# Placement of the TensorE three-way bf16 split of the last one-hot table among the one-hot lookup rounds, with the PSUM banks and semaphores it shares with the pair units

A Trainium2 kernel in raw Bass, reviewed for correctness before it was run.

## The reference

~~~python
import numpy as np
import jax
import jax.numpy as jnp
def _softmax(x, axis=-1):
    return jax.nn.softmax(x, axis=axis)
def _gelu(x):
    return jax.nn.gelu(x, approximate=True)
def _silu(x):
    return jax.nn.silu(x)
def _sigmoid(x):
    return jax.nn.sigmoid(x)
def _layernorm(x, axis=-1, eps=1e-05):
    m = jnp.mean(x, axis=axis, keepdims=True)
    v = jnp.var(x, axis=axis, keepdims=True)
    return (x - m) / jnp.sqrt(v + eps)
def _scatter_add(tgt, idx, src, axis=0):
    return tgt.at[idx].add(src)
def _segment_sum(src, seg, n):
    return jax.ops.segment_sum(src, seg, n)
kernel_name = 'mk_dlrm_tower_d1_rec_r8_ed173d'
def setup_inputs(seed: int=0):
    np.random.seed(seed)
    _w = jnp.asarray
    def _rec_inputs():
        import jax
        import jax.numpy as jnp
        _tk = jax.random.key(seed)
        dense_ctx = jax.random.normal(jax.random.fold_in(_tk, 190), (512, 16), jnp.float32)
        ids = jnp.stack([jax.random.randint(jax.random.fold_in(_tk, 200 + f), (512,), 0, v, jnp.int32) for f, v in enumerate([12500, 1000, 12500, 1000, 12500, 1000, 1250, 12500, 1250, 1000, 1250, 125000, 12500, 1250, 125000, 12500, 12500, 1000, 1250, 1000, 12500, 1000, 12500, 1000, 1000, 1250, 12500, 1250, 1250, 1000, 125000, 125000, 12500, 12500, 1250, 125000, 125000, 1250, 1000, 1250])], axis=1)
        tbl_0 = 0.05 * jax.random.normal(jax.random.fold_in(_tk, 500 + 0), (12500, 32), jnp.float32)
        tbl_1 = 0.05 * jax.random.normal(jax.random.fold_in(_tk, 500 + 1), (1000, 32), jnp.float32)
        tbl_2 = 0.05 * jax.random.normal(jax.random.fold_in(_tk, 500 + 2), (12500, 32), jnp.float32)
        tbl_3 = 0.05 * jax.random.normal(jax.random.fold_in(_tk, 500 + 3), (1000, 32), jnp.float32)
        tbl_4 = 0.05 * jax.random.normal(jax.random.fold_in(_tk, 500 + 4), (12500, 32), jnp.float32)
        tbl_5 = 0.05 * jax.random.normal(jax.random.fold_in(_tk, 500 + 5), (1000, 32), jnp.float32)
        tbl_6 = 0.05 * jax.random.normal(jax.random.fold_in(_tk, 500 + 6), (1250, 32), jnp.float32)
        tbl_7 = 0.05 * jax.random.normal(jax.random.fold_in(_tk, 500 + 7), (12500, 32), jnp.float32)
        tbl_8 = 0.05 * jax.random.normal(jax.random.fold_in(_tk, 500 + 8), (1250, 32), jnp.float32)
        tbl_9 = 0.05 * jax.random.normal(jax.random.fold_in(_tk, 500 + 9), (1000, 32), jnp.float32)
        tbl_10 = 0.05 * jax.random.normal(jax.random.fold_in(_tk, 500 + 10), (1250, 32), jnp.float32)
        tbl_11 = 0.05 * jax.random.normal(jax.random.fold_in(_tk, 500 + 11), (125000, 32), jnp.float32)
        tbl_12 = 0.05 * jax.random.normal(jax.random.fold_in(_tk, 500 + 12), (12500, 32), jnp.float32)
        tbl_13 = 0.05 * jax.random.normal(jax.random.fold_in(_tk, 500 + 13), (1250, 32), jnp.float32)
        tbl_14 = 0.05 * jax.random.normal(jax.random.fold_in(_tk, 500 + 14), (125000, 32), jnp.float32)
        tbl_15 = 0.05 * jax.random.normal(jax.random.fold_in(_tk, 500 + 15), (12500, 32), jnp.float32)
        tbl_16 = 0.05 * jax.random.normal(jax.random.fold_in(_tk, 500 + 16), (12500, 32), jnp.float32)
        tbl_17 = 0.05 * jax.random.normal(jax.random.fold_in(_tk, 500 + 17), (1000, 32), jnp.float32)
        tbl_18 = 0.05 * jax.random.normal(jax.random.fold_in(_tk, 500 + 18), (1250, 32), jnp.float32)
        tbl_19 = 0.05 * jax.random.normal(jax.random.fold_in(_tk, 500 + 19), (1000, 32), jnp.float32)
        tbl_20 = 0.05 * jax.random.normal(jax.random.fold_in(_tk, 500 + 20), (12500, 32), jnp.float32)
        tbl_21 = 0.05 * jax.random.normal(jax.random.fold_in(_tk, 500 + 21), (1000, 32), jnp.float32)
        tbl_22 = 0.05 * jax.random.normal(jax.random.fold_in(_tk, 500 + 22), (12500, 32), jnp.float32)
        tbl_23 = 0.05 * jax.random.normal(jax.random.fold_in(_tk, 500 + 23), (1000, 32), jnp.float32)
        tbl_24 = 0.05 * jax.random.normal(jax.random.fold_in(_tk, 500 + 24), (1000, 32), jnp.float32)
        tbl_25 = 0.05 * jax.random.normal(jax.random.fold_in(_tk, 500 + 25), (1250, 32), jnp.float32)
        tbl_26 = 0.05 * jax.random.normal(jax.random.fold_in(_tk, 500 + 26), (12500, 32), jnp.float32)
        tbl_27 = 0.05 * jax.random.normal(jax.random.fold_in(_tk, 500 + 27), (1250, 32), jnp.float32)
        tbl_28 = 0.05 * jax.random.normal(jax.random.fold_in(_tk, 500 + 28), (1250, 32), jnp.float32)
        tbl_29 = 0.05 * jax.random.normal(jax.random.fold_in(_tk, 500 + 29), (1000, 32), jnp.float32)
        tbl_30 = 0.05 * jax.random.normal(jax.random.fold_in(_tk, 500 + 30), (125000, 32), jnp.float32)
        tbl_31 = 0.05 * jax.random.normal(jax.random.fold_in(_tk, 500 + 31), (125000, 32), jnp.float32)
        tbl_32 = 0.05 * jax.random.normal(jax.random.fold_in(_tk, 500 + 32), (12500, 32), jnp.float32)
        tbl_33 = 0.05 * jax.random.normal(jax.random.fold_in(_tk, 500 + 33), (12500, 32), jnp.float32)
        tbl_34 = 0.05 * jax.random.normal(jax.random.fold_in(_tk, 500 + 34), (1250, 32), jnp.float32)
        tbl_35 = 0.05 * jax.random.normal(jax.random.fold_in(_tk, 500 + 35), (125000, 32), jnp.float32)
        tbl_36 = 0.05 * jax.random.normal(jax.random.fold_in(_tk, 500 + 36), (125000, 32), jnp.float32)
        tbl_37 = 0.05 * jax.random.normal(jax.random.fold_in(_tk, 500 + 37), (1250, 32), jnp.float32)
        tbl_38 = 0.05 * jax.random.normal(jax.random.fold_in(_tk, 500 + 38), (1000, 32), jnp.float32)
        tbl_39 = 0.05 * jax.random.normal(jax.random.fold_in(_tk, 500 + 39), (1250, 32), jnp.float32)
        _rk = jax.random.fold_in(_tk, 7)
        W_top1 = 0.0354441 * jax.random.normal(jax.random.fold_in(_tk, 801), (796, 512), jnp.float32)
        W_top2 = 0.0441942 * jax.random.normal(jax.random.fold_in(_tk, 802), (512, 256), jnp.float32)
        W_top3 = 0.0625 * jax.random.normal(jax.random.fold_in(_tk, 803), (256, 1), jnp.float32)
        b_top1 = jnp.zeros((512,), jnp.float32)
        b_top2 = jnp.zeros((256,), jnp.float32)
        return (dense_ctx, ids, tbl_0, tbl_1, tbl_2, tbl_3, tbl_4, tbl_5, tbl_6, tbl_7, tbl_8, tbl_9, tbl_10, tbl_11, tbl_12, tbl_13, tbl_14, tbl_15, tbl_16, tbl_17, tbl_18, tbl_19, tbl_20, tbl_21, tbl_22, tbl_23, tbl_24, tbl_25, tbl_26, tbl_27, tbl_28, tbl_29, tbl_30, tbl_31, tbl_32, tbl_33, tbl_34, tbl_35, tbl_36, tbl_37, tbl_38, tbl_39, W_top1, b_top1, W_top2, b_top2, W_top3)
    dense_ctx, ids, tbl_0, tbl_1, tbl_2, tbl_3, tbl_4, tbl_5, tbl_6, tbl_7, tbl_8, tbl_9, tbl_10, tbl_11, tbl_12, tbl_13, tbl_14, tbl_15, tbl_16, tbl_17, tbl_18, tbl_19, tbl_20, tbl_21, tbl_22, tbl_23, tbl_24, tbl_25, tbl_26, tbl_27, tbl_28, tbl_29, tbl_30, tbl_31, tbl_32, tbl_33, tbl_34, tbl_35, tbl_36, tbl_37, tbl_38, tbl_39, W_top1, b_top1, W_top2, b_top2, W_top3 = _rec_inputs()
    def _L0_rec_setup():
        import jax, jax.numpy as jnp
        import numpy as np
        NUM_FIELDS = 40
        EMBED_DIM = 32
        BATCH = 512
        NUM_PAIRS = NUM_FIELDS * (NUM_FIELDS - 1) // 2
        key = jax.random.key(seed)
        k1, k2 = jax.random.split(key)
        inputs = jax.random.normal(k1, (BATCH, NUM_FIELDS, EMBED_DIM), dtype=jnp.float32)
        std = (2.0 / (EMBED_DIM + EMBED_DIM)) ** 0.5
        bilinear_matrices = jax.random.normal(k2, (NUM_PAIRS, EMBED_DIM, EMBED_DIM), dtype=jnp.float32) * std
        return {'inputs': inputs, 'bilinear_matrices': bilinear_matrices}
    _L0_rec_all = _L0_rec_setup()
    _L0_rec_in = {k: v for k, v in _L0_rec_all.items() if k in ('bilinear_matrices',)}
    del _L0_rec_all
    return {'dense_ctx': dense_ctx, 'ids': ids, 'tbl_0': tbl_0, 'tbl_1': tbl_1, 'tbl_2': tbl_2, 'tbl_3': tbl_3, 'tbl_4': tbl_4, 'tbl_5': tbl_5, 'tbl_6': tbl_6, 'tbl_7': tbl_7, 'tbl_8': tbl_8, 'tbl_9': tbl_9, 'tbl_10': tbl_10, 'tbl_11': tbl_11, 'tbl_12': tbl_12, 'tbl_13': tbl_13, 'tbl_14': tbl_14, 'tbl_15': tbl_15, 'tbl_16': tbl_16, 'tbl_17': tbl_17, 'tbl_18': tbl_18, 'tbl_19': tbl_19, 'tbl_20': tbl_20, 'tbl_21': tbl_21, 'tbl_22': tbl_22, 'tbl_23': tbl_23, 'tbl_24': tbl_24, 'tbl_25': tbl_25, 'tbl_26': tbl_26, 'tbl_27': tbl_27, 'tbl_28': tbl_28, 'tbl_29': tbl_29, 'tbl_30': tbl_30, 'tbl_31': tbl_31, 'tbl_32': tbl_32, 'tbl_33': tbl_33, 'tbl_34': tbl_34, 'tbl_35': tbl_35, 'tbl_36': tbl_36, 'tbl_37': tbl_37, 'tbl_38': tbl_38, 'tbl_39': tbl_39, 'W_top1': W_top1, 'b_top1': b_top1, 'W_top2': W_top2, 'b_top2': b_top2, 'W_top3': W_top3, 'L0_rec_bilinear_matrices': _L0_rec_in['bilinear_matrices']}
def reference(dense_ctx, ids, tbl_0, tbl_1, tbl_2, tbl_3, tbl_4, tbl_5, tbl_6, tbl_7, tbl_8, tbl_9, tbl_10, tbl_11, tbl_12, tbl_13, tbl_14, tbl_15, tbl_16, tbl_17, tbl_18, tbl_19, tbl_20, tbl_21, tbl_22, tbl_23, tbl_24, tbl_25, tbl_26, tbl_27, tbl_28, tbl_29, tbl_30, tbl_31, tbl_32, tbl_33, tbl_34, tbl_35, tbl_36, tbl_37, tbl_38, tbl_39, W_top1, b_top1, W_top2, b_top2, W_top3, L0_rec_bilinear_matrices):
    import jax
    import jax.numpy as jnp
    def _L0_rec_ref(inputs, bilinear_matrices):
        import jax, jax.numpy as jnp
        import numpy as np
        NUM_FIELDS = 40
        EMBED_DIM = 32
        BATCH = 512
        NUM_PAIRS = NUM_FIELDS * (NUM_FIELDS - 1) // 2
        num_fields = inputs.shape[1]
        iidx, jidx = jnp.triu_indices(num_fields, k=1)
        xi = inputs[:, iidx, :]
        xj = inputs[:, jidx, :]
        out = jnp.einsum('bpd,pde,bpe->bp', xi, bilinear_matrices, xj)
        return out
    e = jnp.stack([tbl_0[ids[:, 0]], tbl_1[ids[:, 1]], tbl_2[ids[:, 2]], tbl_3[ids[:, 3]], tbl_4[ids[:, 4]], tbl_5[ids[:, 5]], tbl_6[ids[:, 6]], tbl_7[ids[:, 7]], tbl_8[ids[:, 8]], tbl_9[ids[:, 9]], tbl_10[ids[:, 10]], tbl_11[ids[:, 11]], tbl_12[ids[:, 12]], tbl_13[ids[:, 13]], tbl_14[ids[:, 14]], tbl_15[ids[:, 15]], tbl_16[ids[:, 16]], tbl_17[ids[:, 17]], tbl_18[ids[:, 18]], tbl_19[ids[:, 19]], tbl_20[ids[:, 20]], tbl_21[ids[:, 21]], tbl_22[ids[:, 22]], tbl_23[ids[:, 23]], tbl_24[ids[:, 24]], tbl_25[ids[:, 25]], tbl_26[ids[:, 26]], tbl_27[ids[:, 27]], tbl_28[ids[:, 28]], tbl_29[ids[:, 29]], tbl_30[ids[:, 30]], tbl_31[ids[:, 31]], tbl_32[ids[:, 32]], tbl_33[ids[:, 33]], tbl_34[ids[:, 34]], tbl_35[ids[:, 35]], tbl_36[ids[:, 36]], tbl_37[ids[:, 37]], tbl_38[ids[:, 38]], tbl_39[ids[:, 39]]], axis=1)
    z = _L0_rec_ref(e, L0_rec_bilinear_matrices)
    z = z.reshape(z.shape[0], -1)
    h = jnp.concatenate([z, dense_ctx], axis=1)
    h = jnp.maximum(h @ W_top1 + b_top1, 0.0)
    h = jnp.maximum(h @ W_top2 + b_top2, 0.0)
    y = h @ W_top3
    return y
_drawn_inputs = setup_inputs
def setup_inputs(seed=0):
    import zlib
    import numpy as np
    out = dict(_drawn_inputs(seed))
    spreads = {'b_top1': (0.0, 0.1), 'b_top2': (0.0, 0.1)}
    factors = {'tbl_0': 3.545,
     'tbl_1': 3.496,
     'tbl_2': 3.452,
     'tbl_3': 2.998,
     'tbl_4': 3.186,
     'tbl_5': 3.057,
     'tbl_6': 3.445,
     'tbl_7': 3.457,
     'tbl_8': 2.914,
     'tbl_9': 3.097,
     'tbl_10': 3.108,
     'tbl_11': 3.366,
     'tbl_12': 2.848,
     'tbl_13': 3.184,
     'tbl_14': 3.05,
     'tbl_15': 3.273,
     'tbl_16': 3.224,
     'tbl_17': 3.118,
     'tbl_18': 3.545,
     'tbl_19': 3.353,
     'tbl_20': 2.893,
     'tbl_21': 3.4,
     'tbl_22': 3.086,
     'tbl_23': 3.026,
     'tbl_24': 3.35,
     'tbl_25': 3.405,
     'tbl_26': 3.024,
     'tbl_27': 3.334,
     'tbl_28': 3.02,
     'tbl_29': 3.127,
     'tbl_30': 3.025,
     'tbl_31': 2.921,
     'tbl_32': 3.287,
     'tbl_33': 3.074,
     'tbl_34': 3.175,
     'tbl_35': 3.076,
     'tbl_36': 3.409,
     'tbl_37': 3.197,
     'tbl_38': 3.402,
     'tbl_39': 3.211}
    for name, (base, spread) in spreads.items():
        noise = np.random.default_rng([zlib.crc32(name.encode()), seed]).standard_normal(out[name].shape)
        drawn = base * np.exp(spread * noise) if base else spread * noise
        out[name] = jnp.asarray(drawn.astype(out[name].dtype))
    for name, factor in factors.items():
        out[name] = (out[name] * factor).astype(out[name].dtype)
    return out
~~~

## The kernel before

This version passed the check below.

~~~python
from contextlib import ExitStack
import numpy as np
import concourse.bass as bass
from concourse import mybir
F32 = mybir.dt.float32
I32 = mybir.dt.int32
I16 = mybir.dt.int16
BF16 = mybir.dt.bfloat16
ALU = mybir.AluOpType
ACT = mybir.ActivationFunctionType
P = 128
BATCH, FIELDS, DIM, DENSE = 512, 40, 32, 16
BT = BATCH // P
G = P // DIM
GROUPS = FIELDS // G
COUPLES = GROUPS // 2
UNITS = GROUPS * GROUPS // 2
PER_BLOCK = DIM // G
BLOCKS = -(-UNITS // PER_BLOCK)
N1, N2 = 512, 256
M1, M2 = N1 // P, N2 // P
FIELD = [
    [1, 3, 5, 9], [17, 19, 21, 23], [0, 2, 4, 7], [6, 8, 10, 13], [12, 15, 16, 20],
    [18, 25, 27, 28], [22, 26, 32, 33], [11, 14, 30, 31], [35, 36, 24, 29], [38, 34, 37, 39],
]
HOT_POS = [0, 1, 3, 5]
HOT_ROWS = [8, 8, 10, 10]
HOTS = len(HOT_POS)
MAX_ROWS = max(HOT_ROWS)
ROUND = [(o, r) for o in range(HOTS) for r in range(HOT_ROWS[o])]
GATHER_POS = [t for t in range(GROUPS) if t not in HOT_POS]
GATHERS = len(GATHER_POS)
CHUNKS = BATCH // DIM
UNIT = []
for c in range(COUPLES):
    UNIT += [(t, u) for t in (2 * c, 2 * c + 1) for u in range(2 * c)] + [(2 * c, 2 * c), (2 * c + 1, 2 * c + 1)]
UNIT[0:4] = UNIT[2:4] + UNIT[0:2]
INNER_PLACE = [0, 1, 3, 2]
MIX_RING = 2
MIX = [(0, 0, P, True), (0, 0, DIM, False), (1, 0, 2 * DIM, False), (1, 2 * DIM, P, True),
       (2, 0, P, False), (2, 3 * DIM, P, True)]
Y_SLOTS = 3
PROD_UNITS = 4
LAG = 2
WARM = 24
FILL = 4
SPLIT_FILL = 7
SPLIT_WAIT = [1, 2]
HOT_RING = 4
BY_SCALAR = {5: 0, 9: 0, 14: 8, 20: 16}
ONES_RING = 3
TENSOR_SPLIT = [2, 3]
SPANS = [(o, c, min(c + BATCH, G * HOT_ROWS[o] * DIM)) for o in TENSOR_SPLIT
         for c in range(0, G * HOT_ROWS[o] * DIM, BATCH)]
SPLIT_STEP = [(n, stage) for o in TENSOR_SPLIT for stage in range(2) for n in range(len(SPANS)) if SPANS[n][0] == o]
SPLIT_BEFORE = [8] * 3 + [12] * 3 + [16] * 3 + [20] * 3
MAT_CHUNKS = [2, 2, 4, 4, 6, 6, 8, 8, 10]
MAT0 = [sum(MAT_CHUNKS[:c]) for c in range(len(MAT_CHUNKS) + 1)]
SEL_COLS = DIM - G
PARTS = [(0, 3), (3, 5)]
LATE_BLOCK = PARTS[-1][1]
L1_STEP = [(i, m, b) for i in range(len(PARTS)) for m in range(M1) for b in range(*PARTS[i])]
LATE_SLOT = [(2 * UNITS - 3 + n) % Y_SLOTS for n in range(Y_SLOTS)]
LATE_BANK = [2 * LATE_SLOT[0], 2 * LATE_SLOT[0] + 1, 2 * LATE_SLOT[1], 2 * LATE_SLOT[1] + 1]
LATE_READ = [2 * UNITS - 2, 2 * UNITS - 2, 2 * UNITS - 1, 2 * UNITS - 1]
L2_BANK = [2 * LATE_SLOT[2], 2 * LATE_SLOT[2] + 1]
def first_unit(t):
    return min(k for k in range(UNITS) if UNIT[k][0] == t)
AFTER = {
    "fill": [0, 0, 0, 6],
    "hot": [-1, -1, -1, -1, -1, -1, -1, -1, -1, -1, -1, -1, -1, -1, -1, -1, -1, -1, -1, -1, -1, -1, -1, -1, -1, -1, 0,
        1, 1, 4, 6, 6, 6, 6, 6, 7],
    "l1": [18, 24, 26, 27, 28, 28, 31, 32, 33, 34, 36, 37, 41, 41, 43, 44, 46, 47, 48, 49],
    "turn": [0, 8, 18, 24, 32, 38],
    "mix": [-1, -1, -1, -1, -1, -1, -1, -1, -1, -1, -1, -1, -1, -1, -1, 0, 0, 1, 2, 2, 3, 3, 3, 5, 7, 7, 7, 9, 9, 11,
        12, 13, 14, 14, 14, 14, 18, 20, 25, 25, 25, 26, 26, 26, 26, 28, 29, 32, 34, 34, 35, 35, 36, 36, 36, 37, 38,
        42, 43, 45],
}
def last_unit(b):
    return min((b + 1) * PER_BLOCK, UNITS) - 1
def schedule():
    steps = []
    for k in range(-1, UNITS + LAG):
        if 0 <= k < UNITS:
            steps.append(("unit", k))
        if k >= LAG:
            steps.append(("sum", k - LAG))
            b, r = divmod(k - LAG, PER_BLOCK)
            if k - LAG == last_unit(b):
                steps.append(("z", b))
        for what in ("fill", "hot", "l1", "mix"):
            for n in [n for n, after in enumerate(AFTER[what]) if after == k]:
                if what == "hot":
                    steps += [("split", i) for i, before in enumerate(SPLIT_BEFORE) if before == n]
                steps.append((what, n))
    return steps
def vector_schedule():
    early = [j for j, after in enumerate(AFTER["hot"]) if after < 0]
    steps = [("hot", j) for j in early]
    for k in range(UNITS):
        steps += [("turn", g) for g, before in enumerate(AFTER["turn"]) if before == k]
        if k == 0:
            first = [("hot", j) for j, after in enumerate(AFTER["hot"]) if after == 0]
            steps += first[:1] + [("unit", 0)] + first[1:]
            continue
        steps += [("hot", j) for j, after in enumerate(AFTER["hot"]) if after == k]
        steps.append(("unit", k))
        steps += [("join", (i - 1) * M1 + m) for (i, m, b), after in zip(L1_STEP, AFTER["l1"])
                  if after == k and i > 0 and b == PARTS[i][1] - 1]
    return steps
def ones_count(k, by_scalar):
    return len([j for j in range(k + 1) if (j in BY_SCALAR) == by_scalar])
def picked(o):
    return sum(HOT_ROWS[:o + 1]) - 1
def ends_bank(what, k):
    if what == "l1":
        return L1_STEP[k][2] == PARTS[L1_STEP[k][0]][1] - 1
    return what == "hot" and k in [picked(o) for o in range(HOTS)]
def bass_dlrm_tower(nc, ids, rows, hot_ids, numbers, negatives, signs, hot_tables, dense, mats, w1, b1, w2, b2, w3, select, dense_sel, out):
    steps = schedule()
    fills = [s for s in steps if ends_bank(*s)]
    def read_by_vector(what, k):
        return what == "l1" and L1_STEP[k][0] > 0
    def bank_free(engine, what, k):
        before = fills[:fills.index((what, k))]
        if before and read_by_vector(*before[-1]):
            engine.wait_ge(joined, len([s for s in before if read_by_vector(*s)]))
        elif before:
            engine.wait_ge(t_out, len([s for s in before if not read_by_vector(*s)]))
    def x_there(engine, t):
        if t in HOT_POS:
            fill = fills.index(("hot", picked(HOT_POS.index(t))))
            engine.wait_ge(t_out, len([s for s in fills[:fill + 1] if not read_by_vector(*s)]))
        else:
            engine.wait_ge(turned, GATHER_POS.index(t) + 1)
    vector_split = [o for o in range(HOTS) if o not in TENSOR_SPLIT]
    split_end = {o: max(i for i, (n, stage) in enumerate(SPLIT_STEP) if SPANS[n][0] == o) + 1 for o in TENSOR_SPLIT}
    vector_rounds = [j for j in range(len(ROUND)) if j not in BY_SCALAR]
    scalar_rounds = [j for j in range(len(ROUND)) if j in BY_SCALAR]
    def mix_slot(g, s):
        return GROUPS + 3 * (g % (2 * MIX_RING)) + s if s < G - 1 else g ^ 1
    with ExitStack() as ctx:
        def sb(name, shape, dt=F32):
            return ctx.enter_context(nc.sbuf_tensor(name, shape, dt))
        def ps(name, shape, dt=F32):
            return ctx.enter_context(nc.psum_tensor(name, shape, dt))
        def sem(name):
            return ctx.enter_context(nc.semaphore(name))
        ids_sb = sb("ids_sb", [P, 2, GATHERS * CHUNKS], I32)
        row = sb("row", [P, GATHERS * CHUNKS], I32)
        x_rows = sb("x_rows", [P, GATHERS, CHUNKS, DIM])
        xt = sb("xt", [P, GROUPS + 3 * 2 * MIX_RING, BATCH])
        m_sb = sb("m_sb", [P, UNITS, P])
        prod = sb("prod", [P, PROD_UNITS, G, BATCH])
        z_t = sb("z_t", [P, BLOCKS, BATCH])
        y = sb("y", [P, BT])
        w2_sb = sb("w2_sb", [P, M1, N2])
        w3_sb = sb("w3_sb", [P, M2])
        b1_sb = sb("b1_sb", [P, M1])
        b2_sb = sb("b2_sb", [P, M2])
        sel = sb("sel", [P, SEL_COLS + DIM])
        dense_sb = sb("dense_sb", [DENSE, BATCH])
        dense_to = sb("dense_to", [DENSE, G, DIM])
        hot_id = sb("hot_id", [P, HOTS, G * BATCH], I16)
        number = sb("number", [P, HOTS, MAX_ROWS])
        negative = sb("negative", [P, len(BY_SCALAR) + 1])
        hot = sb("hot", [P, HOT_RING, G, BATCH], BF16)
        table = sb("table", [P, HOTS, G, MAX_ROWS * DIM])
        pieces = sb("pieces", [P, len(TENSOR_SPLIT), 2, G * MAX_ROWS * DIM], BF16)
        unity = sb("unity", [P, 2, P])
        layer_cols = hot_id[:].rearrange("p o c -> p (o c)").bitcast(F32)
        h1 = layer_cols[:, 0:M1 * BATCH].rearrange("p (m b) -> p m b", m=M1)
        h2 = layer_cols[:, M1 * BATCH:(M1 + M2) * BATCH].rearrange("p (c b) -> p c b", c=M2)
        weight_cols = table[:].rearrange("p o f c -> p (o f c)")
        w1_sb = weight_cols[:, 0:BLOCKS * N1].rearrange("p (b n) -> p b n", b=BLOCKS)
        def ones(j):
            if j in BY_SCALAR:
                n = 2 * (scalar_rounds.index(j) % ONES_RING)
                return z_t[:, 1 + n:3 + n, :].rearrange("p b c -> p (b c)").bitcast(BF16).rearrange(
                    "p (f c) -> p f c", f=G)
            return hot[:, vector_rounds.index(j) % HOT_RING, :, :]
        def whole(o):
            return table[:, o, :, 0:HOT_ROWS[o] * DIM]
        def rest(o):
            place = prod[:, 1 + vector_split.index(o), 0:2, :].rearrange("p s b -> p (s b)")
            return place[:, 0:G * HOT_ROWS[o] * DIM].rearrange("p (f c) -> p f c", f=G)
        def low(o):
            place = prod[:, 1 + vector_split.index(o), 3, :].bitcast(BF16)
            return place[:, 0:G * HOT_ROWS[o] * DIM].rearrange("p (f c) -> p f c", f=G)
        def piece(o, n):
            return pieces[:, TENSOR_SPLIT.index(o), n, 0:G * HOT_ROWS[o] * DIM]
        def upper(words):
            return words.bitcast(BF16).rearrange("p f (c two) -> p f c two", two=2)[:, :, :, 1]
        y_ps = ps("y_ps", [P, 2 * Y_SLOTS, BATCH])
        z_ps = ps("z_ps", [P, BATCH])
        t_ps = ps("t_ps", [P, BATCH])
        ids_in = sem("ids_in")
        cleared = sem("cleared")
        ones_half = sem("ones_half")
        ones_done = sem("ones_done")
        row_done = sem("row_done")
        number_in = sem("number_in")
        negative_in = sem("negative_in")
        hot_id_in = [sem(f"hot_id_in{o}") for o in range(HOTS)]
        table_in = [sem(f"table_in{o}") for o in range(HOTS)]
        sel_in = sem("sel_in")
        dense_in = sem("dense_in")
        w1_in = sem("w1_in")
        head_in = sem("head_in")
        gathered = [sem(f"gathered{g}") for g in range(GATHERS)]
        mats_in = [sem(f"mats_in{c}") for c in range(len(MAT_CHUNKS))]
        rest_done = sem("rest_done")
        unity_in = sem("unity_in")
        split_done = sem("split_done")
        split_out = sem("split_out")
        low_done = sem("low_done")
        hot_done = sem("hot_done")
        hot_used = sem("hot_used")
        turned = sem("turned")
        mixed = sem("mixed")
        part_done = sem("part_done")
        joined = sem("joined")
        t_out = sem("t_out")
        y_done = sem("y_done")
        prod_done = sem("prod_done")
        sum_done = sem("sum_done")
        z_out = sem("z_out")
        l1_done = sem("l1_done")
        l1_added = sem("l1_added")
        l1_out = sem("l1_out")
        l2_done = sem("l2_done")
        l2_out = sem("l2_out")
        l3_done = sem("l3_done")
        y_out = sem("y_out")
        stored = sem("stored")
        block = ctx.enter_context(nc.Block())
        @block.gpsimd
        def _(pool):
            pool.wait_ge(ids_in, 16)
            nc.gpsimd.tensor_tensor(row[:], ids_sb[:, 0, :], ids_sb[:, 1, :], ALU.add).then_inc(row_done, 1)
            pool.wait_ge(row_done, 1)
            for g in range(GATHERS):
                for c in range(CHUNKS):
                    n = g * CHUNKS + c
                    pool.indirect_dma_start(out=x_rows[:, g, c, :], out_offset=None, in_=rows,
                                            in_offset=bass.IndirectOffsetOnAxis(ap=row[:, n:n + 1], axis=0)
                                            ).then_inc(gathered[g], 16)
        @block.sync
        def _(sp):
            def load_mats(c):
                sp.dma_start(m_sb[:, MAT0[c]:MAT0[c + 1], :], mats[:, MAT0[c]:MAT0[c + 1], :]).then_inc(mats_in[c], 16)
            def load_hot_ids(o):
                sp.dma_start(hot_id[:, o, :], hot_ids[:, o, :]).then_inc(hot_id_in[o], 16)
            def load_tables(o):
                cols = slice(0, HOT_ROWS[o] * DIM)
                sp.dma_start(table[:, o, :, cols], hot_tables[:, o, :, cols]).then_inc(table_in[o], 16)
            sp.dma_start(ids_sb[:], ids).then_inc(ids_in, 16)
            for o in range(3):
                load_hot_ids(o)
                load_tables(o)
            load_mats(0)
            for o in range(3, HOTS):
                load_tables(o)
                load_hot_ids(o)
            for c in range(1, 4):
                load_mats(c)
            sp.dma_start(dense_sb[:], dense).then_inc(dense_in, 16)
            sp.dma_start(dense_to[:], dense_sel).then_inc(dense_in, 16)
            for c in range(4, len(MAT_CHUNKS)):
                load_mats(c)
            sp.dma_start(b1_sb[:], b1).then_inc(head_in, 16)
            sp.dma_start(b2_sb[:], b2).then_inc(head_in, 16)
            sp.dma_start(w3_sb[:], w3).then_inc(head_in, 16)
            sp.wait_ge(hot_used, len(ROUND))
            sp.dma_start(w1_sb[:], w1).then_inc(w1_in, 16)
            sp.dma_start(w2_sb[:], w2).then_inc(head_in, 16)
            sp.wait_ge(y_out, 1)
            sp.dma_start(out.rearrange("(p bt) o -> p (bt o)", bt=BT), y[:]).then_inc(stored, 16)
            sp.wait_ge(stored, 16)
        @block.scalar
        def _(act):
            act.dma_start(number[:], numbers).then_inc(number_in, 16)
            act.dma_start(negative[:], negatives).then_inc(negative_in, 16)
            act.dma_start(sel[:], select).then_inc(sel_in, 16)
            act.dma_start(unity[:], signs).then_inc(unity_in, 16)
            for what, k in steps:
                if what == "split":
                    n, stage = SPLIT_STEP[k]
                    o, c0, c1 = SPANS[n]
                    act.wait_ge(split_done, k + 1)
                    nc.scalar.activation(piece(o, stage)[:, c0:c1], y_ps[:, n, 0:c1 - c0],
                                         ACT.Copy).then_inc(split_out, 1)
                if what == "hot":
                    for j in [j for j in scalar_rounds if BY_SCALAR[j] == k]:
                        o, r = ROUND[j]
                        n = scalar_rounds.index(j)
                        act.wait_ge(hot_id_in[o], 16)
                        act.wait_ge(negative_in, 16)
                        if n >= ONES_RING:
                            act.wait_ge(hot_used, scalar_rounds[n - ONES_RING] + 1)
                        columns = ones(j).rearrange("p f b -> p (f b)")
                        nc.scalar.activation(columns, hot_id[:, o, :], ACT.Abs,
                                             bias=negative[:, n:n + 1]).then_inc(ones_half, 1)
                        act.wait_ge(ones_half, n + 1)
                        nc.scalar.activation(columns, columns, ACT.Relu, bias=negative[:, len(BY_SCALAR):],
                                             scale=-1.0).then_inc(ones_done, 1)
                if what == "hot" and ends_bank(what, k):
                    act.wait_ge(hot_used, k + 1)
                    nc.scalar.activation(xt[:, HOT_POS[ROUND[k][0]], :], t_ps[:], ACT.Copy).then_inc(t_out, 1)
                if what == "l1" and ends_bank(what, k) and L1_STEP[k][0] == 0:
                    m = L1_STEP[k][1]
                    if m == 0:
                        act.wait_ge(head_in, 16 * 4)
                    act.wait_ge(part_done, m + 1)
                    nc.scalar.activation(h1[:, m, :], t_ps[:], ACT.Identity, bias=b1_sb[:, m:m + 1]).then_inc(t_out, 1)
                if what == "mix":
                    g, n = divmod(k, len(MIX))
                    s, p0, p1, own = MIX[n]
                    if n == 0 and g >= 2 * MIX_RING:
                        act.wait_ge(prod_done, 2 * UNIT.index((g - 2 * MIX_RING, g - 2 * MIX_RING)) + 2)
                    if n == 0:
                        x_there(act, g)
                        x_there(act, g ^ 1)
                    if n in (1, 5):
                        act.wait_ge(mixed, k)
                    nc.scalar.activation(xt[p0:p1, mix_slot(g, s), :], xt[p0:p1, g if own else g ^ 1, :],
                                         ACT.Copy).then_inc(mixed, 1)
                if what == "z":
                    act.wait_ge(sum_done, last_unit(k) + 1)
                    nc.scalar.activation(z_t[:, k, :], z_ps[:], ACT.Copy).then_inc(z_out, 1)
            for m in range(M1):
                act.wait_ge(l1_added, m + 1)
                nc.scalar.activation(h1[:, m, :], h1[:, m, :], ACT.Relu).then_inc(l1_out, 1)
            for c in range(M2):
                act.wait_ge(l2_done, c + 1)
                nc.scalar.activation(h2[:, c, :], y_ps[:, L2_BANK[c], :], ACT.Relu,
                                     bias=b2_sb[:, c:c + 1]).then_inc(l2_out, 1)
            act.wait_ge(l3_done, 1)
            nc.scalar.activation(y[:], t_ps[:, 0:BT], ACT.Copy).then_inc(y_out, 1)
        @block.vector
        def _(dve):
            nc.vector.memset(prod[:, 0, 0, :], 0.0).then_inc(cleared, 1)
            dve.wait_ge(number_in, 16)
            for what, k in vector_schedule():
                if what == "hot":
                    o, r = ROUND[k]
                    if r == 0:
                        dve.wait_ge(hot_id_in[o], 16)
                    if k not in BY_SCALAR:
                        n = vector_rounds.index(k)
                        if n >= HOT_RING:
                            dve.wait_ge(hot_used, vector_rounds[n - HOT_RING] + 1)
                        nc.vector.tensor_scalar(ones(k).rearrange("p f b -> p (f b)"), hot_id[:, o, :],
                                                number[:, o, r:r + 1], None, ALU.is_equal).then_inc(hot_done, 1)
                    if r == 0 and o in vector_split:
                        dve.wait_ge(table_in[o], 16)
                        nc.vector.tensor_tensor(rest(o), whole(o), upper(whole(o)), ALU.subtract).then_inc(rest_done, 1)
                        dve.wait_ge(rest_done, vector_split.index(o) + 1)
                        nc.vector.tensor_tensor(low(o), rest(o), upper(rest(o)), ALU.subtract).then_inc(low_done, 1)
                if what == "turn":
                    t = GATHER_POS[k]
                    dve.wait_ge(gathered[k], 16 * CHUNKS)
                    nc.vector.transpose(xt[:, t, :], x_rows[:, k, :, :].rearrange("p c d -> p (c d)")).then_inc(turned, 1)
                if what == "join":
                    dve.wait_ge(part_done, M1 + k + 1)
                    if k >= M1:
                        dve.wait_ge(joined, k - M1 + 1)
                    nc.vector.tensor_tensor(h1[:, k % M1, :], t_ps[:], h1[:, k % M1, :], ALU.add).then_inc(joined, 1)
                if what == "unit":
                    t, u = UNIT[k]
                    if u != t and all(v == w or v != t for v, w in UNIT[:k]):
                        x_there(dve, t)
                    if u == t:
                        dve.wait_ge(mixed, len(MIX) * (t + 1))
                        x_there(dve, t ^ 1)
                        third = mix_slot(t, 2)
                        partners = [xt[:, mix_slot(t, 0):mix_slot(t, 0) + 2, :],
                                    xt[:, t ^ 1:third + 1:third - (t ^ 1), :]]
                    else:
                        partners = [xt[:, t, :].unsqueeze(1).to_broadcast([P, 2, BATCH])] * 2
                    for half in range(2):
                        slot = (2 * k + half) % Y_SLOTS
                        dve.wait_ge(y_done, 2 * k + half + 1)
                        if half == 0 and k >= PROD_UNITS:
                            dve.wait_ge(sum_done, k - PROD_UNITS + 1)
                        nc.vector.tensor_tensor(prod[:, k % PROD_UNITS, 2 * half:2 * half + 2, :],
                                                y_ps[:, 2 * slot:2 * slot + 2, :], partners[half],
                                                ALU.mult).then_inc(prod_done, 1)
            dve.wait_ge(joined, M1 * (len(PARTS) - 1))
            for m in range(M1):
                dve.wait_ge(l1_done, m + 1)
                nc.vector.tensor_tensor(h1[:, m, :], y_ps[:, LATE_BANK[m], :], h1[:, m, :], ALU.add).then_inc(l1_added, 1)
        @block.tensor
        def _(pe):
            chunks_seen = 0
            def late_blocks(parts):
                for m in parts:
                    pe.wait_ge(prod_done, LATE_READ[m])
                    for b in range(LATE_BLOCK, BLOCKS - 1):
                        pe.wait_ge(z_out, b + 1)
                        nc.tensor.matmul(y_ps[:, LATE_BANK[m], :], w1_sb[:, b, m * P:(m + 1) * P], z_t[:, b, :],
                                         start=(b == LATE_BLOCK), stop=False, skip_group_check=True)
            def fill(count, start):
                for _ in range(count):
                    nc.tensor.matmul(z_ps[0:DIM, :], sel[:, 0:SEL_COLS].bitcast(BF16)[:, 0:DIM],
                                     hot_id[:, 1, 0:BATCH].bitcast(BF16), start=start, stop=start,
                                     skip_group_check=True)
            pe.wait_ge(cleared, 1)
            zeros = prod[:, 0, 0, :].bitcast(BF16)
            for _ in range(WARM):
                nc.tensor.matmul(y_ps[:, 0, :], zeros[:, BATCH:BATCH + P], zeros[:, 0:BATCH], start=True, stop=True)
            for what, k in steps:
                if what == "split":
                    n, stage = SPLIT_STEP[k]
                    o, c0, c1 = SPANS[n]
                    numbers = table[:, o, :, :].rearrange("p f c -> p (f c)")[:, c0:c1]
                    if k == 0:
                        pe.wait_ge(unity_in, 16)
                    if stage == 0:
                        pe.wait_ge(table_in[o], 16)
                        nc.tensor.matmul(y_ps[:, n, 0:c1 - c0], unity[:, 0, :], numbers, start=True, stop=False,
                                         skip_group_check=True)
                        halves = numbers.bitcast(BF16).rearrange("p (c two) -> p c two", two=2)[:, :, 1]
                    else:
                        pe.wait_ge(split_out, SPLIT_STEP.index((n, 0)) + 1)
                        halves = piece(o, 0)[:, c0:c1]
                    nc.tensor.matmul(y_ps[:, n, 0:c1 - c0],
                                     unity[:, 1, :].bitcast(BF16).rearrange("p (c two) -> p c two", two=2)[:, :, 1],
                                     halves, start=False, stop=(stage == 1), skip_group_check=True).then_inc(split_done, 1)
                if what == "fill":
                    fill(FILL, AFTER["fill"][k] < LAG)
                if what == "hot":
                    o, r = ROUND[k]
                    n = HOT_ROWS[o]
                    if r == 0 and o == 1:
                        pe.wait_ge(sel_in, 16)
                        pe.wait_ge(hot_id_in[1], 16)
                    if r == 0 and o in SPLIT_WAIT:
                        fill(SPLIT_FILL, True)
                    if r == 0:
                        if o in vector_split:
                            pe.wait_ge(low_done, vector_split.index(o) + 1)
                        else:
                            pe.wait_ge(split_out, split_end[o])
                        bank_free(pe, "hot", picked(o))
                    if k in BY_SCALAR:
                        pe.wait_ge(ones_done, scalar_rounds.index(k) + 1)
                    else:
                        pe.wait_ge(hot_done, vector_rounds.index(k) + 1)
                    rows = slice(r * DIM, (r + 1) * DIM)
                    if o in vector_split:
                        parts = [upper(whole(o)), upper(rest(o)), low(o)]
                    else:
                        parts = [upper(whole(o))] + [piece(o, n).rearrange("p (f c) -> p f c", f=G) for n in range(2)]
                    for part in range(3):
                        for f in range(G):
                            last = nc.tensor.matmul(t_ps[f * DIM:(f + 1) * DIM, :], parts[part][:, f, rows],
                                                    ones(k)[:, f, :], start=(r == 0 and part == 0),
                                                    stop=(r == n - 1 and part == 2), skip_group_check=True)
                    last.then_inc(hot_used, 1)
                if what == "l1":
                    i, m, b = L1_STEP[k]
                    first, end = PARTS[i]
                    if i == 0 and m == 0 and b == first:
                        pe.wait_ge(w1_in, 16)
                    if b == first:
                        bank_free(pe, "l1", k + end - first - 1)
                    pe.wait_ge(z_out, b + 1)
                    last = nc.tensor.matmul(t_ps[:], w1_sb[:, b, m * P:(m + 1) * P], z_t[:, b, :],
                                            start=(b == first), stop=(b == end - 1), skip_group_check=True)
                    if b == end - 1:
                        last.then_inc(part_done, 1)
                if what == "unit":
                    t, u = UNIT[k]
                    if k == 0:
                        pe.wait_ge(split_out, len(SPLIT_STEP))
                    if MAT0[chunks_seen] <= k:
                        pe.wait_ge(mats_in[chunks_seen], 16)
                        chunks_seen += 1
                    if all(w != u for _, w in UNIT[:k]):
                        x_there(pe, u)
                    for s in range(G):
                        half = 2 * k + s // 2
                        slot = half % Y_SLOTS
                        place = INNER_PLACE[s] if t == u else s
                        if s % 2 == 0 and half >= Y_SLOTS:
                            pe.wait_ge(prod_done, half - Y_SLOTS + 1)
                        rows = slice(s * DIM, (s + 1) * DIM)
                        last = nc.tensor.matmul(y_ps[:, 2 * slot + place % 2, :], m_sb[rows, k, :], xt[rows, u, :],
                                                start=True, stop=True)
                        if s % 2 == 1:
                            last.then_inc(y_done, 1)
                if what == "sum":
                    b, r = divmod(k, PER_BLOCK)
                    first = r == 0
                    if k == 0:
                        pe.wait_ge(sel_in, 16)
                    if r == 0 and b >= 1:
                        pe.wait_ge(z_out, b)
                    if b == BLOCKS - 1 and r == 0:
                        pe.wait_ge(dense_in, 32)
                        for s in range(G):
                            nc.tensor.matmul(z_ps[s * DIM:(s + 1) * DIM, :], dense_to[:, s, :], dense_sb[:],
                                             start=True, stop=False, skip_group_check=True)
                        first = False
                    pe.wait_ge(prod_done, 2 * k + 2)
                    window = sel[:, SEL_COLS - G * r:SEL_COLS - G * r + DIM]
                    for s in range(G):
                        place = INNER_PLACE[s] if UNIT[k][0] == UNIT[k][1] else s
                        last = nc.tensor.matmul(z_ps[s * DIM:(s + 1) * DIM, :], window, prod[:, k % PROD_UNITS, place, :],
                                                start=first, stop=(k == last_unit(b)), skip_group_check=True)
                    last.then_inc(sum_done, 1)
                    if k == UNITS - 2:
                        late_blocks((0, 1))
            late_blocks((2, 3))
            pe.wait_ge(z_out, BLOCKS)
            for m in range(M1):
                nc.tensor.matmul(y_ps[:, LATE_BANK[m], :], w1_sb[:, BLOCKS - 1, m * P:(m + 1) * P],
                                 z_t[:, BLOCKS - 1, :], start=False, stop=True,
                                 skip_group_check=True).then_inc(l1_done, 1)
            for m in range(M1):
                pe.wait_ge(l1_out, m + 1)
                for c in range(M2):
                    last = nc.tensor.matmul(y_ps[:, L2_BANK[c], :], w2_sb[:, m, c * P:(c + 1) * P], h1[:, m, :],
                                            start=(m == 0), stop=(m == M1 - 1), skip_group_check=True)
                    if m == M1 - 1:
                        last.then_inc(l2_done, 1)
            pe.wait_ge(joined, M1 * (len(PARTS) - 1))
            for c in range(M2):
                pe.wait_ge(l2_out, c + 1)
                for bt in range(BT):
                    last = nc.tensor.matmul(t_ps[:, bt:bt + 1], h2[:, c, bt * P:(bt + 1) * P], w3_sb[:, c:c + 1],
                                            start=(c == 0 and bt == 0), stop=(c == M2 - 1), skip_group_check=True)
            last.then_inc(l3_done, 1)
def pair_index(i, j):
    return i * FIELDS - i * (i + 1) // 2 + j - i - 1
def kernel(**inputs):
    import concourse.bacc as bacc
    from concourse.bass_utils import run_bass_kernel_spmd
    a = {k: np.asarray(v) for k, v in inputs.items()}
    pairs = a["L0_rec_bilinear_matrices"]
    w_top1 = a["W_top1"]
    mats = np.zeros((G, DIM, UNITS, G, DIM), pairs.dtype)
    w1 = np.zeros((BLOCKS, P, N1), w_top1.dtype)
    for k, (t, u) in enumerate(UNIT):
        b, r = divmod(k, PER_BLOCK)
        for s in range(G):
            for jj in range(G):
                i, j = FIELD[u][s], FIELD[t][jj]
                if t == u and jj <= s:
                    j = FIELD[t ^ 1][jj]
                if t == u and jj == s and t % 2 == 1:
                    continue
                mats[s, :, k, jj, :] = pairs[pair_index(i, j)] if i < j else pairs[pair_index(j, i)].T
                w1[b, DIM * s + G * r + jj] = w_top1[pair_index(min(i, j), max(i, j))]
    dense_sel = np.zeros((DENSE, G, DIM), np.float32)
    for q in range(DENSE):
        w1[BLOCKS - 1, DIM * (q // G) + DIM - G + q % G] = w_top1[FIELDS * (FIELDS - 1) // 2 + q]
        dense_sel[q, q // G, DIM - G + q % G] = 1.0
    select = np.zeros((P, SEL_COLS + DIM), np.float32)
    for p in range(P):
        select[p, SEL_COLS + p // DIM] = 1.0
    ids = np.ascontiguousarray(a["ids"].reshape(P, BT, FIELDS).transpose(1, 0, 2).reshape(BATCH, FIELDS))
    lower = ids.view(np.int16).reshape(BATCH, FIELDS, 2)[:, :, 0]
    gather_fields = [f for t in GATHER_POS for f in FIELD[t]]
    by_chunk = ids[:, gather_fields].reshape(CHUNKS, DIM, GATHERS, G)
    sizes = [len(a[f"tbl_{f}"]) for f in gather_fields]
    starts = np.array([sum(sizes[:n]) for n in range(len(sizes))], np.int32).reshape(GATHERS, G)
    first_rows = np.broadcast_to(starts.T[:, None, :, None], (G, DIM, GATHERS, CHUNKS))
    hot_fields = [f for p in HOT_POS for f in FIELD[p]]
    numbers = np.zeros((P, HOTS, MAX_ROWS), np.float32)
    for o in range(HOTS):
        n = HOT_ROWS[o]
        numbers[:, o, :n] = np.arange(P * n).reshape(P, n)
    negatives = np.ones((P, len(BY_SCALAR) + 1), np.float32)
    for n, j in enumerate(sorted(BY_SCALAR)):
        o, r = ROUND[j]
        negatives[:, n] = -(np.arange(P) * HOT_ROWS[o] + r)
    hot_tables = np.zeros((P, HOTS, G, MAX_ROWS, DIM), np.float32)
    for o, t in enumerate(HOT_POS):
        for f in range(G):
            rows = a[f"tbl_{FIELD[t][f]}"]
            padded = np.zeros((P * HOT_ROWS[o], DIM), rows.dtype)
            padded[:len(rows)] = rows
            hot_tables[:, o, f, :HOT_ROWS[o]] = padded.reshape(P, HOT_ROWS[o], DIM)
    arrays = {
        "ids": np.stack([by_chunk.transpose(3, 1, 2, 0), first_rows]).reshape(2, P, GATHERS * CHUNKS).transpose(1, 0, 2),
        "rows": np.concatenate([a[f"tbl_{f}"] for f in gather_fields]),
        "hot_ids": np.broadcast_to(lower[:, hot_fields].T.reshape(1, HOTS, G * BATCH), (P, HOTS, G * BATCH)),
        "numbers": numbers,
        "negatives": negatives,
        "signs": np.stack([np.eye(P, dtype=np.float32), -np.eye(P, dtype=np.float32)], axis=1),
        "hot_tables": hot_tables.reshape(P, HOTS, G, MAX_ROWS * DIM),
        "dense": a["dense_ctx"].reshape(P, BT, DENSE).transpose(2, 1, 0).reshape(DENSE, BATCH),
        "mats": mats.reshape(P, UNITS, P),
        "w1": w1.transpose(1, 0, 2),
        "b1": a["b_top1"].reshape(M1, P).T,
        "w2": a["W_top2"].reshape(M1, P, N2).transpose(1, 0, 2),
        "b2": a["b_top2"].reshape(M2, P).T,
        "w3": a["W_top3"].reshape(M2, P).T,
        "select": select,
        "dense_sel": dense_sel,
    }
    arrays = {k: np.ascontiguousarray(v) for k, v in arrays.items()}
    nc = bacc.Bacc("TRN2", target_bir_lowering=False, num_devices=1)
    dram = {k: nc.dram_tensor(k, v.shape, mybir.dt.from_np(v.dtype), kind="ExternalInput").ap() for k, v in arrays.items()}
    out = nc.dram_tensor("out", (BATCH, 1), F32, kind="ExternalOutput").ap()
    bass_dlrm_tower(nc, out=out, **dram)
    r = run_bass_kernel_spmd(nc, [arrays], core_ids=[0])
    return r.results[0]["out"]
~~~

## The change

Four field groups are looked up as one-hot matmuls against tables cut into three bf16 pieces, and for tables 2 and 3 the TensorE computes the residues in `y_ps` while ScalarE copies them out as bf16. The change moves table 3's two split stages from before rounds 16 and 20 to before rounds 24 and 26. They then sit closer to their first use in round 26. TensorE and ScalarE can run the earlier lookup rounds without stopping for a table that arrives late.

~~~diff
--- before.py
+++ after.py
@@ -52,9 +52,9 @@
 TENSOR_SPLIT = [2, 3]
 SPANS = [(o, c, min(c + BATCH, G * HOT_ROWS[o] * DIM)) for o in TENSOR_SPLIT
          for c in range(0, G * HOT_ROWS[o] * DIM, BATCH)]
 SPLIT_STEP = [(n, stage) for o in TENSOR_SPLIT for stage in range(2) for n in range(len(SPANS)) if SPANS[n][0] == o]
-SPLIT_BEFORE = [8] * 3 + [12] * 3 + [16] * 3 + [20] * 3
+SPLIT_BEFORE = [8] * 3 + [12] * 3 + [24] * 3 + [26] * 3
 MAT_CHUNKS = [2, 2, 4, 4, 6, 6, 8, 8, 10]
 MAT0 = [sum(MAT_CHUNKS[:c]) for c in range(len(MAT_CHUNKS) + 1)]
 SEL_COLS = DIM - G
 PARTS = [(0, 3), (3, 5)]
~~~

## The check

The check is the build for the chip, then a run in the instruction-level simulator with its race detector on. The run must end, and the outputs must be finite and agree with the reference within bounds. The ways it can end:

A. it passes
B. a data race: two accesses to the same memory (SBUF, PSUM or DRAM) that nothing orders, a PSUM bank conflict among them
C. a semaphore race: a wait that different increments can meet, or an increment or clear that is not ordered with a wait and can change what the wait sees
D. deadlock or hang: instructions wait on each other for ever, whether the build finds the cycle, the simulator stops, or the run times out
E. NaN or inf turns up in an output or on the way
F. wrong values: finite, but they differ from the reference by more than the check allows
G. a read of memory that was never written or still holds another tile's data, or an access out of bounds
H. the build refuses the kernel: no space, an operand or instruction that the hardware rules do not allow, or a check of the builder such as low-precision accumulation
I. the chip stops the program with an error

## The review, before the run

**Program order after the change (highest risk).** `SPANS` has 1280 columns per table in pieces of 512, so three spans each for tables 2 and 3. `SPLIT_STEP` therefore has 12 entries: 0–2 and 3–5 for table 2, stages 0 and 1, then 6–8 and 9–11 for table 3. The new list is `[8] * 3 + [12] * 3 + [24] * 3 + [26] * 3`.

`schedule()` emits a split just in front of the hot round it names. `AFTER["hot"]` holds 26 entries of -1, then 0, 1, 1, 4, 6, 6, 6, 6, 6, 7. Rounds 0–25 fall in trip k = -1, and round 26 falls in trip k = 0. In trip 0, `steps.append(("unit", k))` runs first, and only later does the `what` loop reach "fill" and "hot". The order around the boundary is hot 24, hot 25, the mixes, **unit 0**, three fills, **split 9, 10, 11**, hot 26.

**The wait in unit 0.** TensorE opens unit 0 with `if k == 0: pe.wait_ge(split_out, len(SPLIT_STEP))`, which is 12. `split_out` rises by one per ScalarE split copy, and each copy first does `act.wait_ge(split_done, k + 1)`. `split_done` comes only from TensorE's split matmuls. By unit 0 TensorE has issued splits 0–8, so `split_done` and `split_out` both stop at 9. Splits 9–11 stand behind unit 0 in the same instruction stream.

The stuck state is as follows:
- TensorE, at unit 0, wants `split_out` >= 12 and it is 9.
- ScalarE, at split 9, wants `split_done` >= 10 and it is 9.
- VectorE has finished round 26's compare (`hot_used` >= 23, and it is 26) and waits in unit 0 for `y_done` >= 1.
- SyncE waits for `hot_used` >= 36 before loading `w1`.

No other instruction raises these semaphores. In the old list the last split stood before round 20, inside trip -1, so all 12 preceded unit 0.

**Is the wait needed?** Yes. Unit 0 writes slots 0 and 1, banks 0–3 of `y_ps`, and span 3 holds an open accumulation group in bank 3 between its stages. The Trainium skill's PSUM page says a group-starting matmul clears the written bits over the bank and the quadrants it writes. Weakening the wait would therefore exchange the hang for wrong sums or a bank conflict. The splits must stay before unit 0, at round 25 or earlier.

**Anything that fails earlier?**
- Splits 6–8 before round 24 write banks 3–5, which nothing else has used by then. They read `table[3]` behind `table_in[3]`. Safe.
- ScalarE copies of splits 6–8 wait for `split_done` 7–9. They write `piece(3, 0)`, which nobody reads before split 9. Safe.
- Table 2 is unchanged: round 16 waits for `split_out` >= 6, from splits before rounds 8 and 12. Safe.
- The `t_ps` copies after rounds 7, 15 and 25 do not depend on splits 9–11. `t_out` reaches 3, so mixes 0–14 can run, group 2 with `turned` >= 1 from turn 0. Safe.
- The scalar one-hot ring is unchanged: round 20's wait is `hot_used` >= 6, already met. Safe.
- No shape, dtype or operand changes, so the build has nothing new to refuse.
- Numerics would be identical if the splits stood before unit 0.

**Least trusted place:** `[26] * 3` in `SPLIT_BEFORE` against `pe.wait_ge(split_out, len(SPLIT_STEP))` in unit 0.

Chances: A 2%, B 1%, C 1%, D 94%, E 0.5%, F 0.5%, G 0.5%, H 0.4%, I 0.1%.

Forecast: D

## The result

The version deadlocked.

~~~text
DeadlockException: Deadlock detected!
simulate(): machine quiescent with 17 timeline(s) still parked — deadlock:
  core 0 I-1368: parked on SemWait { wait: SyncWait { sync_type: semaphore, id: 137, ant_name: Some("split_out"), wait_mode: sem_ge_imm, wait_value: Some(12), wait_reg: None }, receive_overhead_ns: 12 }
  core 0 I-2202: parked on SemWait { wait: SyncWait { sync_type: semaphore, id: 96, ant_name: Some("barrier_Pool_Activation_PE_DVE_SP_gather"), wait_mode: sem_ge_imm, wait_value: Some(4), wait_reg: None }, receive_overhead_ns: 8 }
  core 0 I-369: parked on SemWait { wait: SyncWait { sync_type: semaphore, id: 140, ant_name: Some("hot_used"), wait_mode: sem_ge_imm, wait_value: Some(36), wait_reg: None }, receive_overhead_ns: 0 }
  core 0 I-452: parked on SemWait { wait: SyncWait { sync_type: semaphore, id: 136, ant_name: Some("split_done"), wait_mode: sem_ge_imm, wait_value: Some(10), wait_reg: None }, receive_overhead_ns: 8 }
  core 0 I-454: parked on DeviceAcquire { device: Engine { engine: Activation, component: WAIT_STAGE }, role: OTHER, parts: DeviceParts { mask: 65535, mode: 0 } }
  core 0 I-456: parked on DeviceAcquire { device: Engine { engine: Activation, component: WAIT_STAGE }, role: OTHER, parts: DeviceParts { mask: 65535, mode: 0 } }
  core 0 I-457: parked on DeviceAcquire { device: Engine { engine: Activation, component: WAIT_STAGE }, role: OTHER, parts: DeviceParts { mask: 65535, mode: 0 } }
  core 0 I-458: parked on DeviceAcquire { device: Engine { engine: Activation, component: WAIT_STAGE }, role: OTHER, parts: DeviceParts { mask: 65535, mode: 0 } }
  core 0 I-460: parked on DeviceAcquire { device: Engine { engine: Activation, component: WAIT_STAGE }, role: OTHER, parts: DeviceParts { mask: 65535, mode: 0 } }
  core 0 I-462: parked on DeviceAcquire { device: Engine { engine: Activation, component: WAIT_STAGE }, role: OTHER, parts: DeviceParts { mask: 65535, mode: 0 } }
  core 0 I-638: parked on SemWait { wait: SyncWait { sync_type: semaphore, id: 146, ant_name: Some("y_done"), wait_mode: sem_ge_imm, wait_value: Some(1), wait_reg: None }, receive_overhead_ns: 7 }
  core 0 I-640: parked on DeviceAcquire { device: Engine { engine: DVE, component: WAIT_STAGE }, role: OTHER, parts: DeviceParts { mask: 65535, mode: 0 } }
  core 0 I-642: parked on DeviceAcquire { device: Engine { engine: DVE, component: WAIT_STAGE }, role: OTHER, parts: DeviceParts { mask: 65535, mode: 0 } }
  core 0 I-644: parked on DeviceAcquire { device: Engine { engine: DVE, component: WAIT_STAGE }, role: OTHER, parts: DeviceParts { mask: 65535, mode: 0 } }
[cut]
~~~

## The repair

A later version passed the same check. Against the failing version:

~~~diff
--- before.py
+++ after.py
@@ -45,15 +45,15 @@
 WARM = 24
 FILL = 4
 SPLIT_FILL = 7
-SPLIT_WAIT = [1, 2]
+SPLIT_WAIT = [1]
 HOT_RING = 4
-BY_SCALAR = {5: 0, 9: 0, 14: 8, 20: 16}
+BY_SCALAR = {5: 0, 9: 0, 14: 8}
 ONES_RING = 3
-TENSOR_SPLIT = [2, 3]
+TENSOR_SPLIT = [3]
 SPANS = [(o, c, min(c + BATCH, G * HOT_ROWS[o] * DIM)) for o in TENSOR_SPLIT
          for c in range(0, G * HOT_ROWS[o] * DIM, BATCH)]
 SPLIT_STEP = [(n, stage) for o in TENSOR_SPLIT for stage in range(2) for n in range(len(SPANS)) if SPANS[n][0] == o]
-SPLIT_BEFORE = [8] * 3 + [12] * 3 + [24] * 3 + [26] * 3
+SPLIT_BEFORE = [16] * 3 + [24] * 3
 MAT_CHUNKS = [2, 2, 4, 4, 6, 6, 8, 8, 10]
 MAT0 = [sum(MAT_CHUNKS[:c]) for c in range(len(MAT_CHUNKS) + 1)]
 SEL_COLS = DIM - G
@@ -67,14 +67,14 @@
 def first_unit(t):
     return min(k for k in range(UNITS) if UNIT[k][0] == t)
 AFTER = {
-    "fill": [0, 0, 0, 6],
+    "fill": [0, 0, 1, 7],
     "hot": [-1, -1, -1, -1, -1, -1, -1, -1, -1, -1, -1, -1, -1, -1, -1, -1, -1, -1, -1, -1, -1, -1, -1, -1, -1, -1, 0,
-        1, 1, 4, 6, 6, 6, 6, 6, 7],
-    "l1": [18, 24, 26, 27, 28, 28, 31, 32, 33, 34, 36, 37, 41, 41, 43, 44, 46, 47, 48, 49],
-    "turn": [0, 8, 18, 24, 32, 38],
-    "mix": [-1, -1, -1, -1, -1, -1, -1, -1, -1, -1, -1, -1, -1, -1, -1, 0, 0, 1, 2, 2, 3, 3, 3, 5, 7, 7, 7, 9, 9, 11,
-        12, 13, 14, 14, 14, 14, 18, 20, 25, 25, 25, 26, 26, 26, 26, 28, 29, 32, 34, 34, 35, 35, 36, 36, 36, 37, 38,
-        42, 43, 45],
+        1, 1, 1, 4, 4, 5, 5, 6, 6],
+    "l1": [17, 24, 26, 27, 27, 27, 32, 32, 33, 34, 35, 37, 41, 41, 42, 43, 47, 48, 49, 49],
+    "turn": [0, 8, 18, 24, 32, 35],
+    "mix": [-1, -1, -1, -1, -1, -1, -1, 0, 0, 0, 0, 0, 0, 0, 0, 0, 0, 0, 0, 2, 3, 3, 3, 4, 6, 6, 6, 8, 8, 10, 10, 12,
+        12, 14, 14, 14, 18, 20, 22, 22, 22, 23, 26, 26, 26, 29, 29, 32, 33, 34, 35, 35, 35, 36, 36, 37, 37, 42, 45,
+        46],
 }
 def last_unit(b):
     return min((b + 1) * PER_BLOCK, UNITS) - 1
@@ -182,11 +182,12 @@
         def whole(o):
             return table[:, o, :, 0:HOT_ROWS[o] * DIM]
         def rest(o):
-            place = prod[:, 1 + vector_split.index(o), 0:2, :].rearrange("p s b -> p (s b)")
+            place = prod[:, 1 + vector_split.index(o), :, :].rearrange("p s b -> p (s b)")
             return place[:, 0:G * HOT_ROWS[o] * DIM].rearrange("p (f c) -> p f c", f=G)
         def low(o):
-            place = prod[:, 1 + vector_split.index(o), 3, :].bitcast(BF16)
-            return place[:, 0:G * HOT_ROWS[o] * DIM].rearrange("p (f c) -> p f c", f=G)
+            place = prod[:, 1 + vector_split.index(o), :, :].rearrange("p s b -> p (s b)").bitcast(BF16)
+            words = G * HOT_ROWS[o] * DIM
+            return place[:, 2 * words:3 * words].rearrange("p (f c) -> p f c", f=G)
         def piece(o, n):
             return pieces[:, TENSOR_SPLIT.index(o), n, 0:G * HOT_ROWS[o] * DIM]
         def upper(words):
~~~

## Which parts matter

Each of these was run through the same check:

- the repair without its part at lines 70 to 77 (from `"fill": [0, 0, 0, 6],`) of the failing version: passed the check
- only the part of the repair at lines 48 to 52 (from `SPLIT_WAIT = [1, 2]`) of the failing version: was refused by the build ("IndexError: list index out of range /   line 608, in kernel: bass_dlrm_tower(nc, out=out, **dram) /   line 280, in bass_dlrm_tower: @block.scalar")
- the repair without its part at lines 56 to 56 (from `SPLIT_BEFORE = [8] * 3 + [12] * 3 + [24] * 3 + [26] * 3`) of the failing version: was refused by the build ("IndexError: list index out of range /   line 609, in kernel: bass_dlrm_tower(nc, out=out, **dram) /   line 281, in bass_dlrm_tower: @block.scalar")
- the repair without its part at lines 185 to 189 (from `place = prod[:, 1 + vector_split.index(o), 0:2, :].rearrange("p s b ->`) of the failing version: was refused by the build ("IndexError: slice (Some(0), Some(1280), None) for dimension 1 is out of range [0, 1024] for [128, 1024] /   line 608, in kernel: bass_dlrm_tower(nc, out=out, **dram) /   line 340, in bass_dlrm_tower: @block.vector")
- only the part of the repair at lines 56 to 56 (from `SPLIT_BEFORE = [8] * 3 + [12] * 3 + [24] * 3 + [26] * 3`) of the failing version: deadlocked, as before
- only the part of the repair at lines 70 to 77 (from `"fill": [0, 0, 0, 6],`) of the failing version: deadlocked, as before

## Why

The change edits one list. `SPLIT_BEFORE` becomes `[8] * 3 + [12] * 3 + [24] * 3 + [26] * 3`, so entries 9, 10 and 11, the second stage of table 3, are emitted in front of round 26.

`AFTER["hot"]` holds 26 entries of -1, and its next entry, for round 26, is 0. In trip 0 `schedule()` appends `("unit", k)` first and handles "hot" afterwards. TensorE therefore meets unit 0 first and splits 9 to 11 later. In the old list the last three splits stood before round 20, in trip -1, ahead of unit 0.

Unit 0 opens with `pe.wait_ge(split_out, len(SPLIT_STEP))`. Two tables, three spans and two stages make 12 steps. Nine splits precede unit 0, so `split_done` and `split_out` both stop at 9.

In TensorE's order the waiter, unit 0, comes before splits 9 to 11, which alone can raise `split_done` to 10. In ScalarE's order split 9 opens with `act.wait_ge(split_done, k + 1)`, that is 10, and the copy behind it is the next increment of `split_out`. So TensorE at unit 0 waits for ScalarE's copy for split 9, and that copy waits for a matmul that stands behind unit 0 on TensorE.

The message matches: `split_out` with `wait_value: Some(12)` and `split_done` with `wait_value: Some(10)`. Round 26 also waits for 12 through `split_end[o]`, but that wait stands after splits 9 to 11. A park at `split_done` 10 and VectorE's park at `y_done` 1 place TensorE at unit 0. The park at `hot_used` 36 is SyncE's wait before `w1`, a consequence.

The repair makes `TENSOR_SPLIT = [3]`, which leaves six split steps, and sets `SPLIT_BEFORE = [16] * 3 + [24] * 3`. The last split now precedes round 24, in trip -1, and the wait in unit 0 asks for 6. The wait lines are untouched, so this puts the holder ahead of the waiter and cures the fault.

The runs of parts show the following:
- The repair's new `AFTER` tables are no part of the cure. Without them the repair passed, and alone they deadlocked, since round 26 stays at 0.
- The lists at lines 48 to 52 and line 56 go together: lines 48 to 52 without line 56 are refused with an IndexError, because 12 entries in `SPLIT_BEFORE` index six in `SPLIT_STEP`, and line 56 alone deadlocked, as explained below.
- The new `rest` and `low` are needed only because table 2 moves to VectorE. Its 1280 columns do not fit the old 1024.
- Line 56 alone deadlocked, but by the code for another reason. Only six of 12 splits are emitted, and round 16 waits for `split_out` 6 with three issued. The tool text of that run is not shown.

`SPLIT_WAIT` and the removed entry 20 of `BY_SCALAR` share a part with `TENSOR_SPLIT` and were not run apart; the cycle as counted uses neither.

The smallest repair is to put the last three entries at 24 or 25, not ahead of entries 6 to 8 whose copies they wait for, for example `[24] * 3 + [25] * 3` (not run). Restoring the old line is known to pass. No run tried `[24] * 3` for splits 6 to 8 with a legal last group, so its harmlessness rests on the code. Deleting the wait in unit 0 was not run either. Unit 0 writes bank 3 of `y_ps`, where span 3 is still open between its stages.

## On a chip

It would hang on a chip too: the two waits are real semaphore waits in two engine streams, and nothing else increments either semaphore. The Trainium skill's page on debugging hangs names an unsatisfiable set of semaphore waits as a cause of kernel hangs, and an execute that outlives its limit ends in a timeout; no chip run is shown.

## The review in hindsight

The review was right. The deciding step was to expand `schedule()` across the boundary between trips -1 and 0: "hot 24, hot 25, the mixes, **unit 0**, three fills, **split 9, 10, 11**, hot 26". Treating 26 as merely six rounds later than 20 would have missed that it lies on the other side of unit 0.

It then set the total in `len(SPLIT_STEP)` against the number issued by that point, 12 against 9. From this it predicted the values 12, 10, 1 and 36 for `split_out`, `split_done`, `y_done` and `hot_used`, all of which the tool printed.

Its claim that weakening the wait would bring wrong sums or a bank conflict follows from the bank numbers, but no run shown tests it. No real flaw stands out.

## What to carry to other kernels

When a step in a generated schedule is moved, expand the program order around its old and new place and look for a wait on the full count that now stands ahead of some of the increments it counts. An index that grows by a little can cross a trip boundary, as 26 did here while 24 did not. When a list of positions is paired with a list of steps, check that their lengths agree: here a longer position list failed the build, and a shorter one left steps out and deadlocked.
